# A change to a kernel

A Trainium2 kernel in raw Bass. Each change is traced through the code before it is run; then its result is given, and at the end why.

## The reference

~~~python
import numpy as np
import jax
import jax.numpy as jnp
def _softmax(x, axis=-1):
    return jax.nn.softmax(x, axis=axis)
def _gelu(x):
    return jax.nn.gelu(x, approximate=True)
def _silu(x):
    return jax.nn.silu(x)
def _sigmoid(x):
    return jax.nn.sigmoid(x)
def _layernorm(x, axis=-1, eps=1e-05):
    m = jnp.mean(x, axis=axis, keepdims=True)
    v = jnp.var(x, axis=axis, keepdims=True)
    return (x - m) / jnp.sqrt(v + eps)
def _scatter_add(tgt, idx, src, axis=0):
    return tgt.at[idx].add(src)
def _segment_sum(src, seg, n):
    return jax.ops.segment_sum(src, seg, n)
kernel_name = 'mk_adj_preln_d2_adj_r2_860890'
def setup_inputs(seed: int=0):
    np.random.seed(seed)
    _w = jnp.asarray
    def _rec_inputs():
        import jax
        import jax.numpy as jnp
        _gk = jax.random.key(seed)
        x = -0.0002928 + 1 * jax.random.normal(jax.random.fold_in(_gk, 1), (2048, 256), jnp.float32)
        _a = jax.random.bernoulli(jax.random.fold_in(_gk, 2), 0.0078125, (2048, 2048))
        _a = jnp.logical_or(_a, jnp.swapaxes(_a, -1, -2))
        _a = jnp.logical_or(_a, jnp.eye(2048, dtype=bool))
        _af = _a.astype(jnp.float32)
        _af = _af * jax.random.uniform(jax.random.fold_in(_gk, 3), (2048, 2048), jnp.float32, 0.05, 1)
        adj = _af
        return (x, adj)
    x, adj = _rec_inputs()
    def _L0_gnn_setup():
        import jax, jax.numpy as jnp
        import numpy as np
        N, IN_DIM, OUT_DIM = (4096, 256, 256)
        ALPHA = 0.2
        EPS = 1e-09
        key = jax.random.key(seed)
        k1, k2, k3, k4, k5 = jax.random.split(key, 5)
        feat = jax.random.normal(k1, (N, IN_DIM), dtype=jnp.float32)
        counting_attn = jax.random.uniform(k2, (N, N), dtype=jnp.float32)
        W = jax.random.normal(k3, (IN_DIM, OUT_DIM), dtype=jnp.float32) / np.sqrt(IN_DIM)
        attn_l = jax.random.normal(k4, (OUT_DIM, 1), dtype=jnp.float32) * 0.1
        attn_r = jax.random.normal(k5, (OUT_DIM, 1), dtype=jnp.float32) * 0.1
        return {'feat': feat, 'counting_attn': counting_attn, 'W': W, 'attn_l': attn_l, 'attn_r': attn_r}
    _L0_gnn_all = _L0_gnn_setup()
    _L0_gnn_in = {k: v for k, v in _L0_gnn_all.items() if k in ('W', 'attn_l', 'attn_r')}
    del _L0_gnn_all
    def _L1_gnn_setup():
        import jax, jax.numpy as jnp
        import numpy as np
        N, D_IN, D_ATTN, STEPS, P_NUC, TAU = (2048, 256, 64, 2, 0.9, 1.0)
        LN_EPS = 1e-05
        def _xavier(key, shape):
            fan_in, fan_out = (shape[-2], shape[-1])
            lim = np.sqrt(6.0 / (fan_in + fan_out))
            return jax.random.uniform(key, shape, jnp.float32, -lim, lim)
        def _adj_from_feats(Xa, W1, W2, W3):
            Q = Xa @ W1
            K = Xa @ W3
            logits = Q @ W2 @ K.T / TAU
            idx = jnp.argsort(-logits, axis=1)
            vals = jnp.take_along_axis(logits, idx, axis=1)
            csum = jnp.cumsum(jax.nn.softmax(vals, axis=1), axis=1)
            k_i = jnp.sum(csum < P_NUC, axis=1) + 1
            ranks = jnp.arange(logits.shape[1])[None, :]
            keep_sorted = ranks < k_i[:, None]
            inv = jnp.argsort(idx, axis=1)
            keep = jnp.take_along_axis(keep_sorted, inv, axis=1)
            masked = jnp.where(keep, logits, -jnp.inf)
            return jax.nn.softmax(masked, axis=1)
        key = jax.random.key(seed)
        ks = jax.random.split(key, 9)
        return {'X': jax.random.normal(ks[0], (N, D_IN), jnp.float32), 'S': jax.random.uniform(ks[1], (N, N), jnp.float32), 'W1': _xavier(ks[2], (D_IN, D_ATTN)), 'W2': _xavier(ks[3], (D_ATTN, D_ATTN)), 'W3': _xavier(ks[4], (D_IN, D_ATTN)), 'U1': _xavier(ks[5], (STEPS, D_IN, D_IN)), 'U2': _xavier(ks[6], (STEPS, D_IN, D_IN)), 'U3': _xavier(ks[7], (STEPS, D_IN, D_IN)), 'gamma': jnp.ones((D_IN,), jnp.float32), 'beta': jnp.zeros((D_IN,), jnp.float32)}
    _L1_gnn_all = _L1_gnn_setup()
    _L1_gnn_in = {k: v for k, v in _L1_gnn_all.items() if k in ('W1', 'W2', 'W3', 'U1', 'U2', 'U3', 'gamma', 'beta')}
    del _L1_gnn_all
    return {'x': x, 'adj': adj, 'L0_gnn_W': _L0_gnn_in['W'], 'L0_gnn_attn_l': _L0_gnn_in['attn_l'], 'L0_gnn_attn_r': _L0_gnn_in['attn_r'], 'L1_gnn_W1': _L1_gnn_in['W1'], 'L1_gnn_W2': _L1_gnn_in['W2'], 'L1_gnn_W3': _L1_gnn_in['W3'], 'L1_gnn_U1': _L1_gnn_in['U1'], 'L1_gnn_U2': _L1_gnn_in['U2'], 'L1_gnn_U3': _L1_gnn_in['U3'], 'L1_gnn_gamma': _L1_gnn_in['gamma'], 'L1_gnn_beta': _L1_gnn_in['beta']}
def reference(x, adj, L0_gnn_W, L0_gnn_attn_l, L0_gnn_attn_r, L1_gnn_W1, L1_gnn_W2, L1_gnn_W3, L1_gnn_U1, L1_gnn_U2, L1_gnn_U3, L1_gnn_gamma, L1_gnn_beta):
    import jax
    import jax.numpy as jnp
    def _L0_gnn_ref(feat, counting_attn, W, attn_l, attn_r):
        import jax, jax.numpy as jnp
        import numpy as np
        N, IN_DIM, OUT_DIM = (4096, 256, 256)
        ALPHA = 0.2
        EPS = 1e-09
        h = feat @ W
        a1 = h @ attn_l
        a2 = h @ attn_r
        a = jax.nn.leaky_relu(a1 + a2.T, ALPHA)
        a = a - jnp.max(a, axis=1, keepdims=True)
        nomi = jnp.exp(a) * counting_attn
        deno = jnp.sum(nomi, axis=1, keepdims=True)
        a_nor = nomi / (deno + EPS)
        ret = jax.nn.elu(a_nor @ h)
        return ret
    def _L1_gnn_ref(X, S, W1, W2, W3, U1, U2, U3, gamma, beta):
        import jax, jax.numpy as jnp
        import numpy as np
        N, D_IN, D_ATTN, STEPS, P_NUC, TAU = (2048, 256, 64, 2, 0.9, 1.0)
        LN_EPS = 1e-05
        def _xavier(key, shape):
            fan_in, fan_out = (shape[-2], shape[-1])
            lim = np.sqrt(6.0 / (fan_in + fan_out))
            return jax.random.uniform(key, shape, jnp.float32, -lim, lim)
        def _adj_from_feats(Xa, W1, W2, W3):
            Q = Xa @ W1
            K = Xa @ W3
            logits = Q @ W2 @ K.T / TAU
            idx = jnp.argsort(-logits, axis=1)
            vals = jnp.take_along_axis(logits, idx, axis=1)
            csum = jnp.cumsum(jax.nn.softmax(vals, axis=1), axis=1)
            k_i = jnp.sum(csum < P_NUC, axis=1) + 1
            ranks = jnp.arange(logits.shape[1])[None, :]
            keep_sorted = ranks < k_i[:, None]
            inv = jnp.argsort(idx, axis=1)
            keep = jnp.take_along_axis(keep_sorted, inv, axis=1)
            masked = jnp.where(keep, logits, -jnp.inf)
            return jax.nn.softmax(masked, axis=1)
        n = X.shape[0]
        S = S + jnp.eye(n, dtype=X.dtype)
        Rf = S / jnp.clip(S.sum(axis=1, keepdims=True), 1e-12)
        Rb = S / jnp.clip(S.sum(axis=0), 1e-12)[:, None]
        Xf, Xb, Xa = (X, X, X)
        Z = jnp.zeros_like(X)
        for s in range(STEPS):
            A = _adj_from_feats(Xa, W1, W2, W3)
            Xf = Rf @ Xf
            Xb = Rb @ Xb
            Xa = A @ Xa
            Z = Z + (Xf @ U1[s] + Xb @ U2[s] + Xa @ U3[s])
        Y = X + Z
        mu = Y.mean(axis=-1, keepdims=True)
        var = Y.var(axis=-1, keepdims=True)
        return (Y - mu) / jnp.sqrt(var + LN_EPS) * gamma + beta
    h = jnp.maximum(_layernorm(x, axis=-1), 0.0)
    x = x + _L0_gnn_ref(h, adj, L0_gnn_W, L0_gnn_attn_l, L0_gnn_attn_r)
    h = jnp.maximum(_layernorm(x, axis=-1), 0.0)
    x = x + _L1_gnn_ref(h, adj, L1_gnn_W1, L1_gnn_W2, L1_gnn_W3, L1_gnn_U1, L1_gnn_U2, L1_gnn_U3, L1_gnn_gamma, L1_gnn_beta)
    return x
_drawn_inputs = setup_inputs
def setup_inputs(seed=0):
    import zlib
    import numpy as np
    out = dict(_drawn_inputs(seed))
    spreads = {'L1_gnn_gamma': (1.0, 0.2), 'L1_gnn_beta': (0.0, 0.1)}
    factors = {}
    for name, (base, spread) in spreads.items():
        noise = np.random.default_rng([zlib.crc32(name.encode()), seed]).standard_normal(out[name].shape)
        drawn = base * np.exp(spread * noise) if base else spread * noise
        out[name] = jnp.asarray(drawn.astype(out[name].dtype))
    for name, factor in factors.items():
        out[name] = (out[name] * factor).astype(out[name].dtype)
    return out
~~~

## The kernel

This version passes the check below. Parts that the changes do not touch are left out, as marked.

~~~python
import concourse.bass as bass
import concourse.mybir as mybir
from concourse.alu_op_type import AluOpType as ALU
N = 2048
D = 256
DA = 64
P = 128
NT = N // P
KD = D // P
BANK = 512
NQ = N // BANK
ALPHA = 0.2
EPS_ATT = 1e-9
EPS_LN = 1e-5
P_NUC = 0.9
LOG2_RANGE = 15.0
STEPS = 20
RATIO = [2.0 ** (LOG2_RANGE / 2 ** (k + 1)) for k in range(STEPS)]
LOW_END = (1 - P_NUC) / N * (1 - 1e-5)
COARSE = (5, 8)
FINE = (9, 12)
LIFTS = (2, 4)
MARGIN = 1 + 1e-6
SLOTS = 4
SEG = 64
NSEG = N // SEG
NC = 8 * NSEG
SIDE_FIRST = (4, 3)
FIRST_BETWEEN = ((1, 1, 3, 0), (0, 0, 0, 3))
EARLY = (4, 1)
LIFTS_BEFORE = ({"mix": 1, "spread": 1, "use_mix": 1, "use_spread": 1}, {"mix": 1, "second": 4})
PLACES = ((3, 3, 16), (0, 0, 8))
CHECK_EARLY = 2
H2_FIRST = 6
OUT_PARTS = ((0, NT // 2 - 1), (NT // 2 - 1, NT - 2), (NT - 2, NT))
def staggered(items):
    tasks = []
    for i in range(len(items) + 2):
        for lag, what in enumerate(("", "turn_", "use_")):
            if 0 <= i - lag < len(items):
                kind, t = items[i - lag]
                tasks.append((what + kind, t))
    return tasks
def order_of_step(step):
    side = [("spread" if step == 0 else "second", t) for t in range(NT)]
    first, side = side[:SIDE_FIRST[step]], side[SIDE_FIRST[step]:]
    first = staggered(first) if step == 0 else first
    tasks = []
    if step == 0:
        tasks += [("xt", q) for q in range(6)] + [("gk", 0), ("gk", 1), ("xt", 6), ("xt", 7), ("gk", 2), ("gk", 3)]
    for t, n in zip(range(SLOTS), FIRST_BETWEEN[step]):
        tasks += [("logits", t)] + first[:n]
        first = first[n:]
    tasks += first
    for a in range(0, NT, 2):
        logits = [("logits", t + SLOTS) for t in (a, a + 1) if t + SLOTS < NT]
        mixes = [("mix", a), ("mix", a + 1)]
        now, side = side[:2], side[2:]
        for logit in logits[:1]:
            tasks.insert(len(tasks) - EARLY[step], logit)
        tasks += [("flip", a), ("flip", a + 1)] + logits[1:]
        if step == 0:
            if a == NT - 2:
                tasks += mixes + [("turn_" + k, t) for k, t in mixes] + [("next_gk", NQ - 1)]
                tasks += [("use_" + k, t) for k, t in mixes]
            else:
                tasks += staggered(mixes + now)
            if a == NT - 4:
                tasks += [("next_gk", q) for q in range(NQ - 1)]
        else:
            tasks += mixes[:1] + now[:1] + mixes[1:] + now[1:]
    assert not side
    return tasks
ORDER = [order_of_step(0), order_of_step(1)]
def scalar_order(step):
    tasks, lifts = [], []
    order = list(ORDER[step])
    for t in range(0, NT - SLOTS, 2):
        order.remove(("logits", t + SLOTS))
        order.insert(order.index(("flip", t)) + 1, ("logits", t + SLOTS))
    for kind, t in order:
        if kind in LIFTS_BEFORE[step]:
            for _ in range(LIFTS_BEFORE[step][kind]):
                if lifts:
                    tasks.append(lifts.pop(0))
                    if lifts and lifts[0][0] == "steer":
                        tasks.append(lifts.pop(0))
        if kind == "flip" and t % 2 == 0:
            tasks += lifts
            lifts = []
        tasks.append((kind, t))
        if kind == "logits" and t % 2 and t > 1:
            q = t // 2
            tasks.append(("lift_from", q))
# ... lines 95 to 97 left out
def coarse_units(q, coarse, first):
    units = [("begin", q)]
    for k in range(first, coarse):
        units += [("probe", 2 * q, k), ("probe", 2 * q + 1, k)]
        units += [("compare", q, k), ("factor", q, k), ("move", q, k)]
    return units
def search_units(step):
    coarse, lifts = COARSE[step], LIFTS[step]
    pairs = NT // 2
    units = [("max", 0), ("max", 1)]
    ahead = coarse_units(0, coarse, 0)
    units += ahead[:6] + [("max", 2)] + ahead[6:11] + [("max", 3)] + ahead[11:]
    for q in range(pairs):
        units += [("collect", 2 * q), ("collect", 2 * q + 1), ("resolve", q)]
# ... lines 112 to 116 left out
        before, check, after = PLACES[step]
# ... lines 118 to 121 left out
    def __init__(self, sem):
        self.sem, self.n = sem, 0
    def on(self, ins, by=1):
        self.n += by
        ins.then_inc(self.sem, by)
        return self.n
def build(nc, x, adj, W, attn_l, attn_r, W1, W2, W3, U1, U2, U3, gamma, beta, out):
    from contextlib import ExitStack
    f32 = mybir.dt.float32
    ACT = mybir.ActivationFunctionType
    AX = mybir.AxisListType.X
    adjT_dram = nc.dram_tensor("adjT_scratch", [NT, P, NT * P], f32, kind="Internal").ap()
    x1_dram = nc.dram_tensor("x1_scratch", [P, NT * D], f32, kind="Internal").ap()
    rows = lambda ap: ap.rearrange("(t p) d -> p t d", p=P)
    with ExitStack() as ctx:
        def sb(name, shape):
            return ctx.enter_context(nc.sbuf_tensor(name, shape, f32))
        def sem(name):
            return ctx.enter_context(nc.semaphore(name))
# ... lines 141 to 143 left out
        XT = sb("XT", [P, KD, N])
# ... lines 145 to 186 left out
        lost_any = ctx.enter_context(nc.sbuf_tensor("lost_any", [P, NT], mybir.dt.int32))
        arena = sb("arena", [P, 33792])
        at = [0]
        def view(words):
            v = arena[:, at[0]:at[0] + words]
            at[0] += words
            return v
# ... lines 194 to 210 left out
        lifted = ctx.enter_context(nc.sbuf_tensor("lifted", [P, 4 * D], f32))
# ... lines 212 to 215 left out
        at[0] = 0
        V = view(NT * 2 * D).rearrange("p (t d) -> p t d", t=NT)
        V3 = view(NT * D).rearrange("p (t d) -> p t d", t=NT)
        GT = view(N)
        KT = view(N // 2)
        E = view(SLOTS * N).rearrange("p (s n) -> p s n", s=SLOTS)
        AT = view(2 * N).rearrange("p (s n) -> p s n", s=2)
        ST = view(2 * N).rearrange("p (s n) -> p s n", s=2)
        nat = view(2 * D).rearrange("p (s n) -> p s n", s=2)
        natT = view(2 * D).rearrange("p (s n) -> p s n", s=2)
        yA = view(2 * 2 * D).rearrange("p (s n) -> p s n", s=2)
        x1r = arena[:, 0:NT * D]
        top8, sum2, sum4 = (st6[:].rearrange("p a b -> p (a b)")[:, 32 * i:32 * i + 32].rearrange("p (s n) -> p s n", s=2)
                            for i in range(3))
        cut = yt
        gam = arena[:, NT * D:NT * D + D]
        bet = arena[:, NT * D + D:NT * D + 2 * D]
        nth, aim, above, signs, rest, nlift0, nlift1, side_of = off1, off2, deno, rden, sm, sm2, rsum, csum
        junk = mbuf[:].bitcast(mybir.dt.uint8).rearrange("p (s n) -> p s n", s=2)
        junk2 = ctx.enter_context(nc.sbuf_tensor("junk2", [P, 2, NC], mybir.dt.uint8))
        Lp = ctx.enter_context(nc.psum_tensor("Lp", [P, NQ, BANK], f32))
        pr = ctx.enter_context(nc.psum_tensor("pr", [P, 2, BANK], f32))
        tr = ctx.enter_context(nc.psum_tensor("tr", [P, 2, BANK], f32))
# ... lines 239 to 251 left out
        exp_set = sem("exp_set")
        att_set = sem("att_set")
        rsum_set = sem("rsum_set")
        colacc_set = sem("colacc_set")
        adjq_full, adjq_free = sem("adjq_full"), sem("adjq_free")
        attq_full, attq_free = sem("attq_full"), sem("attq_free")
        tr_full, tr_free = sem("tr_full"), sem("tr_free")
        pr_full, pr_free = sem("pr_full"), sem("pr_free")
        l_full, l_free = sem("l_full"), sem("l_free")
        max_set = sem("max_set")
        keep_set = sem("keep_set")
        lift_set = sem("lift_set")
        lost_set, any_set = sem("lost_set"), sem("any_set")
        slow_done = sem("slow_done")
        rz_set = sem("rz_set")
        ym_set, ee_set, x1_set = sem("ym_set"), sem("ee_set"), sem("x1_set")
        y_set = sem("y_set")
        eye_set = sem("eye_set")
        inv_set = sem("inv_set")
        xb_set = sem("xb_set")
        out_set = sem("out_set")
        vec_done, act_done, pool_done = sem("vec_done"), sem("act_done"), sem("pool_done")
        TR_H = 0
        TR_W1 = TR_H + NT // 2
        TR_X = TR_W1 + 1
        PR_WL = 0
        PR_A2 = PR_WL + 1
        PR_W12 = PR_A2 + NQ
        PR_H2 = PR_W12 + 1
        PR_Y = PR_H2 + NT
        PR_CS = PR_Y + NT
        PR_GK = PR_CS + 1
        Y_KINDS = (("use_mix", "use_spread"), ("mix", "second"))
        uses = {"xt": (1, 0, 0), "gk": (0, 2, 0), "next_gk": (0, 2, 0), "logits": (0, 0, 0), "flip": (4, 0, 0), "mix": (0, 1, 0), "turn_mix": (1, 0, 0), "use_mix": (0, 1, 1),
                "spread": (0, 1, 0), "turn_spread": (1, 0, 0), "use_spread": (0, 2, 1), "second": (0, 1, 1)}
        TRU, PRU, YU = {}, {}, {}
        ntr, npr, ny = TR_X, PR_GK, 0
        for step in range(2):
            for kind, t in ORDER[step]:
                key = (step, kind, t)
                TRU[key], PRU[key], YU[key] = ntr, npr, ny
                a, b, c = uses[kind] if (step == 0 or kind != "mix") else (0, 1, 1)
                ntr, npr, ny = ntr + a, npr + b, ny + c
        GK_DONE = [PRU[(0, "gk", NQ - 1)] + 2, PRU[(0, "next_gk", NQ - 1)] + 2]
        LN_PARTS = ((0, NT), (0, NT - 4), (NT - 4, NT), (0, NT - 2), (NT - 2, NT))
        items = [(k, t) for k, t in ORDER[0] if k in ("mix", "spread")]
        y_parts = [(s, k, t) for s in range(2) for k, t in ORDER[s] if k in Y_KINDS[s]]
        panels = [(s, k, t) for s in range(2) for k, t in ORDER[s] if k in ("spread", "second")]
        CHECK_BEFORE, seen = [], 0
        for s in range(2):
            for kind, t in ORDER[s]:
                if kind == "flip" and t % 2 == 0:
                    seen = s * NT // 2 + t // 2 + 1
                    for m in range(max(0, len(CHECK_BEFORE) - CHECK_EARLY), len(CHECK_BEFORE)):
                        CHECK_BEFORE[m] = seen
                if kind in Y_KINDS[s]:
                    CHECK_BEFORE.append(seen)
        block = ctx.enter_context(nc.Block())
        @block.sync
        def _(sp):
            sp.dma_start(We[:, :, 0:D], rows(W)).then_inc(w0_in, 16)
            for i, a in enumerate((attn_l, attn_r)):
                sp.dma_start(albc[:, i, :],
                             a.rearrange("d o -> o d").to_broadcast([P, D])).then_inc(w0_in, 16)
            for i in range(4):
                part = slice(i * NT // 4, (i + 1) * NT // 4)
                sp.dma_start(Xb[:, part, :], rows(x)[:, part, :]).then_inc(x_in[i], 16)
            def load_adj(t):
                if t >= 3:
                    u = t - 2
                    sp.wait_ge(att_set, u)
                    sp.wait_ge(rsum_set, u)
                    sp.wait_ge(colacc_set, u)
                    sp.wait_ge(adjq_full, 4 * u)
                sp.dma_start(adjn[:, t % 3, :], adj[t * P:(t + 1) * P, :]).then_inc(adj_in[t % 3], 16)
            load_adj(0)
            sp.dma_start(W1s[:], rows(W1)).then_inc(w1_in, 16)
            sp.dma_start(W2s[:], W2).then_inc(w1_in, 16)
            for i in range(2):
                sp.dma_start(W3s[:, :, i, :], rows(W3)).then_inc(w1_in, 16)
            for s in range(2):
                sp.dma_start(U12s[:, :, s, 0:D], rows(U1[s])).then_inc(w1_in, 16)
                sp.dma_start(U12s[:, :, s, D:2 * D], rows(U2[s])).then_inc(w1_in, 16)
                sp.dma_start(U3s[:, :, s * D:(s + 1) * D], rows(U3[s])).then_inc(w1_in, 16)
            load_adj(1)
            load_adj(2)
            for t in range(NT):
                sp.wait_ge(eye_set, t + 1)
                sp.dma_start(adjT_dram[t], adjT[:, t % 2, :]).then_inc(adjT_out[t % 2], 16)
                if t + 3 < NT:
                    load_adj(t + 3)
            sp.wait_ge(x1_set, NT)
            sp.dma_start(x1_dram, Xb[:].rearrange("p t d -> p (t d)")).then_inc(x1_out, 16)
            for s in range(2):
                sp.wait_ge(adjT_out[s], 16 * NT // 2)
            sp.wait_ge(h_set, 2 * NT)
            sp.wait_ge(pr_free, PR_CS + 1)
            for n, panel in enumerate(panels):
                if n >= 2:
                    sp.wait_ge(pr_full, PRU[panels[n - 2]] + 1)
                sp.dma_start(ST[:, n % 2, :], adjT_dram[panel[2]]).then_inc(st_in[n % 2], 16)
            sp.wait_ge(pr_full, PRU[panels[-1]] + 1)
            sp.wait_ge(x1_out, 16)
            sp.dma_start(gam, gamma.rearrange("(o d) -> o d", o=1).to_broadcast([P, D])).then_inc(x1_in, 16)
            sp.dma_start(bet, beta.rearrange("(o d) -> o d", o=1).to_broadcast([P, D])).then_inc(x1_in, 16)
            sp.dma_start(x1r, x1_dram).then_inc(x1_in, 16)
            for first, end in OUT_PARTS:
                sp.wait_ge(out_set, end)
                sp.dma_start(rows(out)[:, first:end, :], Xb[:, first:end, :]).then_inc(y_out, 16)
            sp.wait_ge(y_out, 16 * len(OUT_PARTS))
        @block.gpsimd
        def _(pool):
            done = Tally(pool_done)
            n = done.on(nc.gpsimd.memset(ident[:], 0.0))
            nc.gpsimd.memset(ones[:], 1.0).then_inc(consts_set, 1)
            pool.wait_ge(pool_done, n)
            nc.gpsimd.affine_select(out=ident[:], in_=ident[:], compare_op=ALU.not_equal, fill=1.0, base=0,
                                    pattern=[[-1, P]], channel_multiplier=1).then_inc(consts_set, 1)
            for t in range(NT):
                pool.wait_ge(adj_in[t % 3], 16 * (t // 3 + 1))
                if t == 0:
                    nc.gpsimd.tensor_copy(colacc[:], adjn[:, 0, :]).then_inc(colacc_set, 1)
                else:
                    pool.wait_ge(colacc_set, t)
                    nc.gpsimd.tensor_tensor(out=colacc[:], in0=colacc[:], in1=adjn[:, t % 3, :],
                                            op=ALU.add).then_inc(colacc_set, 1)
                pool.wait_ge(adjq_free, 4 * (t + 1))
                own = adjT[:, t % 2, t * P:(t + 1) * P]
                nc.gpsimd.tensor_tensor(out=own, in0=own, in1=ident[:], op=ALU.add).then_inc(eye_set, 1)
            pool.wait_ge(x1_out, 16)
            pool.wait_ge(h_set, 2 * NT)
            n = done.on(nc.gpsimd.tensor_copy(Xb[:], Xn[:]))
            checks = 0
            for m, (s, kind, t) in enumerate(y_parts):
                while checks < CHECK_BEFORE[m]:
                    pool.wait_ge(lost_set, checks + 1)
                    one = slice(checks, checks + 1)
                    nc.gpsimd.partition_all_reduce(lost_any[:, one], lost_pair[:, one], P,
                                                   bass.bass_isa.ReduceOp.max).then_inc(any_set, 1)
                    checks += 1
                    if checks == NT:
                        pool.wait_ge(x1_in, 48)
                        for t in range(NT):
                            nc.gpsimd.tensor_tensor(out=x1r[:, t * D:(t + 1) * D], in0=x1r[:, t * D:(t + 1) * D],
                                                    in1=bet, op=ALU.add).then_inc(xb_set, 1)
                pool.wait_ge(pool_done, n)
                pool.wait_ge(pr_free, PRU[(s, kind, t)] + 1)
                halves = 1 if kind in ("mix", "use_mix") else 2
                for i in range(halves):
                    add = nc.gpsimd.tensor_tensor(out=Xb[:, t, :], in0=Xb[:, t, :],
                                                  in1=yA[:, m % 2, i * D:(i + 1) * D], op=ALU.add)
                    if i < halves - 1:
                        n = done.on(add)
                        pool.wait_ge(pool_done, n)
                add.then_inc(y_set, 1)
                if m + 1 < len(y_parts):
                    pool.wait_ge(y_set, m + 1)
        @block.scalar
        def _(act):
            done = Tally(act_done)
            def copy(out_, in_, scale=1.0):
                return nc.scalar.activation(out_, in_, ACT.Copy, scale=scale)
            def roots(n):
                a, b = LN_PARTS[n]
                act.wait_ge(var_set, n + 1)
                nc.scalar.activation(sd[:, a:b], ve[:, a:b], ACT.Sqrt).then_inc(sqrt_set, 1)
            def normalise(t):
                nc.scalar.activation(Xn[:, t, :], Xb[:, t, :], ACT.Relu, bias=nmr[:, t:t + 1],
                                     scale=rstd[:, t:t + 1]).then_inc(h_set, 1)
            def flipped(n, q):
                act.wait_ge(tr_full, n + 1)
                copy(XT[:, :, q * 2 * P:(q + 1) * 2 * P],
                     tr[:, n % 2, :].rearrange("p (c n) -> p c n", c=KD)).then_inc(tr_free, 1)
            def a2_row(q):
                n = PR_A2 + q
                act.wait_ge(pr_full, n + 1)
                copy(a2bc[:, q * BANK:(q + 1) * BANK], pr[:, n % 2, :]).then_inc(pr_free, 1)
            def h2_rows(t):
                n = PR_H2 + t
                act.wait_ge(pr_full, n + 1)
                copy(h2[:, t, 0:D], pr[:, n % 2, 0:D]).then_inc(pr_free, 1)
# ... lines 433 to 446 left out
            act.wait_ge(tr_full, TR_W1 + 1)
            copy(W1T, tr[0:DA, TR_W1 % 2, 0:D]).then_inc(tr_free, 1)
            act.wait_ge(pr_full, PR_W12 + 1)
            w12 = pr[:, PR_W12 % 2, 0:KD * DA].rearrange("p (c n) -> p c n", c=KD)
            copy(W12[:, :, 0, :], w12)
            copy(W12[:, :, 1, :], w12).then_inc(pr_free, 1)
            def weights(t):
                if t >= 2:
                    act.wait_ge(attq_full, 4 * (t - 1))
                if t == 0:
                    act.wait_ge(pr_free, PR_A2 + NQ)
                    act.wait_ge(nm_set, 1)
                nc.scalar.activation(att[:, t % 2, :], a2bc[:], ACT.Exp, bias=off1[:, t:t + 1])
                nc.scalar.activation(att2[:, t % 2, :], a2bc[:], ACT.Exp, bias=off2[:, t:t + 1],
                                     scale=ALPHA).then_inc(exp_set, 1)
            def adj_rows(t):
                act.wait_ge(adj_in[t % 3], 16 * (t // 3 + 1))
                if t >= 2:
                    act.wait_ge(rsum_set, t - 1)
                nc.scalar.activation(junk[:, t % 2, :], adjn[:, t % 3, :], ACT.Copy,
                                     accum_out=rsum[:, t:t + 1]).then_inc(rsum_set, 1)
            def elu_exp(t):
                act.wait_ge(ym_set, t + 1)
                nc.scalar.activation(tA[:, t % 2, :], tA[:, t % 2, :], ACT.Exp).then_inc(ee_set, 1)
# ... lines 471 to 501 left out
            for step in range(2):
                moved = 0
                for task in scalar_order(step):
                    kind, t = task[0], task[1]
                    if kind in ("lift_from", "lift", "steer"):
# ... lines 507 to 514 left out
                        if kind == "lift":
                            e = E[:, t % SLOTS, :]
                            act.wait_ge(act_done, max(moved, done.n - 1))
                            done.on(nc.scalar.activation(lifted[:, 0, :], e, ACT.Relu, bias=nth[:, t:t + 1],
                                                         accum_out=above[:, t:t + 1]))
                            act.wait_ge(act_done, max(moved, done.n - 1))
                            done.on(nc.scalar.activation(lifted[:, 1, :], e, ACT.Sign, bias=nth[:, t:t + 1],
                                                         accum_out=signs[:, t:t + 1]))
# ... lines 523 to 560 left out
                    if kind in ("gk", "next_gk"):
# ... lines 562 to 570 left out
                        part = slice(half * DA, (half + 1) * DA)
                        copy(KT[part, col * BANK:(col + 1) * BANK], pr[part, (v + 1) % 2, :]).then_inc(pr_free, 1)
                    if kind == "logits":
                        if g == 0:
# ... lines 575 to 581 left out
                    if kind == "flip":
                        for q in range(4):
                            act.wait_ge(tr_full, u + q + 1)
                            copy(AT[:, t % 2, q * BANK:(q + 1) * BANK], tr[:, (u + q) % 2, :]).then_inc(tr_free, 1)
                    if kind == "spread" or kind == "mix" and step == 0:
                        k = items.index((kind, t))
# ... lines 588 to 590 left out
                        copy(nat[:, k % 2, :], pr[:, v % 2, 0:D],
                             rz[:, t:t + 1] if kind == "mix" else 1.0).then_inc(pr_free, 1)
                    if kind in ("turn_mix", "turn_spread"):
                        k = items.index((kind[5:], t))
                        act.wait_ge(tr_full, u + 1)
                        where = XT[:, :, t * P:(t + 1) * P] if kind == "turn_mix" else \
                            natT[:, k % 2, :].rearrange("p (c n) -> p c n", c=KD)
                        copy(where, tr[:, u % 2, 0:D].rearrange("p (c n) -> p c n", c=KD)).then_inc(tr_free, 1)
                    if kind in Y_KINDS[step] and m >= 2:
                        act.wait_ge(y_set, m - 1)
# ... lines 601 to 628 left out
        def _(pe):
            pe.wait_ge(consts_set, 2)
            def ring(free, n, depth=2):
                if n >= depth:
                    pe.wait_ge(free, n - depth + 1)
            def flip_rows(base, h_base, q):
                n = base + q
                pe.wait_ge(h_set, h_base + 2 * q + 2)
                ring(tr_free, n)
                for i in range(2):
                    for c in range(KD):
                        last = nc.tensor.transpose(tr[:, n % 2, (2 * c + i) * P:(2 * c + i + 1) * P],
                                                   Xn[:, 2 * q + i, c * P:(c + 1) * P], ident[:])
                last.then_inc(tr_full, 1)
            def a2_row(q):
                n = PR_A2 + q
                pe.wait_ge(wl_set, 2)
                pe.wait_ge(tr_free, TR_H + 2 * q + 2)
                ring(pr_free, n)
                for c in range(KD):
                    last = nc.tensor.matmul(pr[:, n % 2, :], wrb[:, c, :], XT[:, c, q * BANK:(q + 1) * BANK],
                                            start=c == 0, stop=c == KD - 1)
                last.then_inc(pr_full, 1)
            pe.wait_ge(wl_set, 1)
            for c in range(KD):
                last = nc.tensor.matmul(pr[:, PR_WL % 2, c * P:(c + 1) * P], wlb[:, c, :], ident[:],
# ... lines 655 to 661 left out
            a2_row(3)
            pe.wait_ge(w1_in, 16 * 10)
            ring(tr_free, TR_W1)
            for c in range(KD):
                last = nc.tensor.transpose(tr[0:DA, TR_W1 % 2, c * P:(c + 1) * P], W1s[:, c, :], ident[:])
            last.then_inc(tr_full, 1)
            pe.wait_ge(tr_free, TR_W1 + 1)
            ring(pr_free, PR_W12)
            for c in range(KD):
# ... lines 671 to 680 left out
            def adj_flip(t, q):
                n = 4 * t + q
                if n < 2:
                    pe.wait_ge(tr_free, TR_W1 + 1)
                pe.wait_ge(adj_in[t % 3], 16 * (t // 3 + 1))
                ring(adjq_free, n)
                for i in range(4):
                    j = (4 * q + i) * P
                    last = nc.tensor.transpose(tr[:, n % 2, i * P:(i + 1) * P], adjn[:, t % 3, j:j + P], ident[:])
                last.then_inc(adjq_full, 1)
            def att_flips(t):
                pe.wait_ge(att_set, t + 1)
                for q in range(4):
                    n = 4 * t + q
                    ring(attq_free, n, 4)
                    for i in range(4):
                        j = (4 * q + i) * P
                        last = nc.tensor.transpose(Lp[:, q, i * P:(i + 1) * P], att[:, t % 2, j:j + P], ident[:])
                    last.then_inc(attq_full, 1)
            def product(n, panel, right, width):
                ring(pr_free, n)
                for j in range(NT):
                    last = nc.tensor.matmul(pr[:, n % 2, 0:width], panel[:, j * P:(j + 1) * P], right[:, j, 0:width],
                                            start=j == 0, stop=j == NT - 1)
                last.then_inc(pr_full, 1)
            for q in range(4):
                adj_flip(0, q)
            att_flips(0)
            for t in range(NT):
                if 0 < t < NT - 1:
                    att_flips(t + 1)
                n = PR_Y + t
                pe.wait_ge(attq_free, 4 * (t + 1))
                if t == 0:
                    pe.wait_ge(pr_free, PR_Y)
                ring(pr_free, n)
                for j in range(NT):
                    if t + 1 < NT and j % 4 == 2:
                        adj_flip(t + 1, j // 4)
                    last = nc.tensor.matmul(pr[:, n % 2, 0:D], attT[:, t % 2, j * P:(j + 1) * P], h2[:, j, 0:D],
                                            start=j == 0, stop=j == NT - 1)
                last.then_inc(pr_full, 1)
                if t == 0:
                    att_flips(1)
            pe.wait_ge(adjq_free, 4 * NT)
            pe.wait_ge(colacc_set, NT)
            ring(pr_free, PR_CS)
            for j in range(NT):
                last = nc.tensor.matmul(pr[:, PR_CS % 2, j:j + 1], colacc[:, j * P:(j + 1) * P], ones[:, 0:1],
                                        start=True, stop=True)
            last.then_inc(pr_full, 1)
            np_ = [0]
            for step in range(2):
                for kind, t in ORDER[step]:
                    key = (step, kind, t)
                    u, v = TRU[key], PRU[key]
                    g = step * NT + t
                    if kind == "xt":
                        flip_rows(u - t, NT, t)
                    if kind in ("gk", "next_gk"):
                        pe.wait_ge(tr_free, TRU[(0, "xt", 2 * t + 1)] + 1 if kind == "gk" else TRU[(0, "turn_mix", 4 * t + 3)] + 1)
                        for i, w in enumerate((W12, W3s)):
                            ring(pr_free, v + i)
                            for c in range(KD):
                                last = nc.tensor.matmul(pr[:, (v + i) % 2, :], w[:, c, :, :].rearrange("p a b -> p (a b)"),
                                                        XT[:, c, t * BANK:(t + 1) * BANK],
                                                        start=c == 0, stop=c == KD - 1)
                            last.then_inc(pr_full, 1)
                    if kind == "logits":
                        if g:
                            pe.wait_ge(l_free, g)
                        if t == 0:
                            pe.wait_ge(pr_free, GK_DONE[step])
                        for q in (0, 2, 1, 3):
                            part = slice(q // 2 * DA, (q // 2 + 1) * DA)
                            last = nc.tensor.matmul(Lp[:, q, :], GT[part, t * P:(t + 1) * P],
                                                    KT[part, q % 2 * BANK:(q % 2 + 1) * BANK],
                                                    start=True, stop=True)
                        last.then_inc(l_full, 1)
                    if kind == "flip":
                        pe.wait_ge(keep_set, g + 1)
                        for q in range(4):
                            ring(tr_free, u + q)
                            for i in range(4):
                                j = (4 * q + i) * P
                                last = nc.tensor.transpose(tr[:, (u + q) % 2, i * P:(i + 1) * P],
                                                           E[:, t % SLOTS, j:j + P], ident[:])
                            last.then_inc(tr_full, 1)
                    if kind == "mix":
                        pe.wait_ge(tr_free, TRU[(step, "flip", t)] + 4)
                        product(v, AT[:, t % 2, :], V3 if step else Xn, D)
                    if kind == "spread":
                        pe.wait_ge(st_in[np_[0] % 2], 16 * (np_[0] // 2 + 1))
                        product(v, ST[:, np_[0] % 2, :], Xn, D)
                        np_[0] += 1
                    if kind == "second":
                        pe.wait_ge(pr_free, PRU[(0, "use_spread", NT - 1)] + 2)
                        pe.wait_ge(st_in[np_[0] % 2], 16 * (np_[0] // 2 + 1))
                        product(v, ST[:, np_[0] % 2, :], V, 2 * D)
                        np_[0] += 1
                    if kind in ("turn_mix", "turn_spread"):
                        product_key = (0, kind[5:], t)
                        k = items.index(product_key[1:])
                        pe.wait_ge(pr_free, PRU[product_key] + 1)
                        ring(tr_free, u)
                        for c in range(KD):
                            last = nc.tensor.transpose(tr[:, u % 2, c * P:(c + 1) * P], nat[:, k % 2, c * P:(c + 1) * P],
                                                       ident[:])
                        last.then_inc(tr_full, 1)
                    if kind in ("use_mix", "use_spread"):
                        turn = "turn_" + kind[4:]
                        k = items.index((kind[4:], t))
                        pe.wait_ge(tr_free, TRU[(0, turn, t)] + 1)
                        for s in range(1 if kind == "use_mix" else 2):
                            ring(pr_free, v + s)
                            for c in range(KD):
                                if kind == "use_mix":
                                    left, right = XT[:, c, t * P:(t + 1) * P], U3s[:, c, :]
                                else:
                                    left, right = natT[:, k % 2, c * P:(c + 1) * P], U12s[:, c, s, :]
                                last = nc.tensor.matmul(pr[:, (v + s) % 2, :], left, right,
# ... lines 802 to 804 left out
        def _(dve):
            done = Tally(vec_done)
            def link(ins):
                done.on(ins)
                dve.wait_ge(vec_done, done.n)
            def stats(tiles, ready=None):
                for t in tiles:
                    if ready:
                        ready(t)
                    n = done.on(nc.vector.bn_stats(st6[:, t, :], Xb[:, t, :]))
                    if t > tiles[0]:
                        dve.wait_ge(vec_done, n - 1)
                        n = done.on(nc.vector.bn_aggr(mv[:, t - 1, :], st6[:, t - 1, :]))
                dve.wait_ge(vec_done, done.n)
                link(nc.vector.bn_aggr(mv[:, tiles[-1], :], st6[:, tiles[-1], :]))
            def scales(n, shift=True):
                a, b = LN_PARTS[n]
                part = slice(a, b)
                nc.vector.tensor_scalar(out=ve[:, part], in0=mv[:, part, 1], scalar1=EPS_LN, scalar2=None,
                                        op0=ALU.add).then_inc(var_set, 1)
                dve.wait_ge(sqrt_set, n + 1)
                link(nc.vector.reciprocal(y0[:, part], sd[:, part]))
# ... lines 827 to 831 left out
                if shift:
                    nc.vector.scalar_tensor_tensor(out=nmr[:, part], in0=mv[:, part, 0], scalar=-1.0,
                                                   in1=rstd[:, part], op0=ALU.mult, op1=ALU.mult).then_inc(norm_set, 1)
            dve.wait_ge(w0_in, 48)
            for i in range(2):
# ... lines 837 to 865 left out
            def elu_parts(t):
                n = PR_Y + t
                dve.wait_ge(pr_full, n + 1)
                if t >= 2:
                    dve.wait_ge(ee_set, t - 1)
                nc.vector.tensor_scalar(out=tA[:, t % 2, :], in0=pr[:, n % 2, 0:D], scalar1=rden[:, t:t + 1],
                                        scalar2=0.0, op0=ALU.mult, op1=ALU.min).then_inc(ym_set, 1)
                nc.vector.tensor_scalar(out=tB[:, t % 2, :], in0=pr[:, n % 2, 0:D], scalar1=rden[:, t:t + 1],
                                        scalar2=0.0, op0=ALU.mult, op1=ALU.max).then_inc(pr_free, 1)
            def residual(t):
                dve.wait_ge(ee_set, t + 1)
                dve.wait_ge(pr_free, PR_Y + t + 1)
                link(nc.vector.scalar_tensor_tensor(out=tB[:, t % 2, :], in0=tA[:, t % 2, :], scalar=-1.0,
                                                    in1=tB[:, t % 2, :], op0=ALU.add, op1=ALU.add))
                nc.vector.tensor_tensor(out=Xb[:, t, :], in0=Xb[:, t, :], in1=tB[:, t % 2, :],
                                        op=ALU.add).then_inc(x1_set, 1)
                dve.wait_ge(x1_set, t + 1)
                stats(range(t, t + 1))
# ... lines 884 to 920 left out
            def bisect(i, first, unread, rows_of):
                two = slice(2 * i, 2 * i + 2)
                with dve.Fori(first, STEPS, 1) as k:
# ... lines 924 to 932 left out
                    nc.vector.tensor_scalar(out=fs[:, two], in0=cs[:, two], scalar1=ups[:, bass.ds(k, 1)],
                                            scalar2=downs[:, bass.ds(k, 1)], op0=ALU.mult,
                                            op1=ALU.add).then_inc(slow_done, 1)
                    dve.wait_ge(slow_done, 4)
                    nc.vector.tensor_tensor(out=th[:, two], in0=th[:, two], in1=fs[:, two],
                                            op=ALU.mult).then_inc(slow_done, 1)
                    dve.wait_ge(slow_done, 5)
            def take(i, flags):
                two = slice(2 * i, 2 * i + 2)
                dve.sem_clear(slow_done)
                nc.vector.tensor_scalar(out=fs[:, two], in0=flags[:, two], scalar1=0.0, scalar2=None,
                                        op0=ALU.is_equal).then_inc(slow_done, 1)
                dve.wait_ge(slow_done, 1)
                nc.vector.tensor_tensor(out=cut[:, two], in0=cut[:, two], in1=fs[:, two],
                                        op=ALU.mult).then_inc(slow_done, 1)
                dve.wait_ge(slow_done, 2)
                nc.vector.tensor_tensor(out=cut[:, two], in0=cut[:, two], in1=th[:, two],
                                        op=ALU.max).then_inc(slow_done, 1)
                dve.wait_ge(slow_done, 3)
            def whole_rows(i):
                two = slice(2 * i, 2 * i + 2)
                dve.sem_clear(slow_done)
                nc.vector.tensor_scalar(out=Ts[:, two], in0=Zs[:, two], scalar1=P_NUC, scalar2=None,
                                        op0=ALU.mult).then_inc(slow_done, 1)
                nc.vector.tensor_scalar(out=th[:, two], in0=Zs[:, two], scalar1=LOW_END * RATIO[0], scalar2=None,
                                        op0=ALU.mult).then_inc(slow_done, 1)
                dve.wait_ge(slow_done, 2)
                bisect(i, 0, lambda t: junk[:, t % 2, :], lambda t: E[:, t % SLOTS, :])
                take(i, lost)
# ... lines 962 to 964 left out
            for step in range(2):
                coarse = COARSE[step]
                probed, compared, factored, moved = {}, {}, {}, {}
                for unit in search_units(step):
# ... lines 969 to 985 left out
                    if kind == "probe":
                        e = E[:, i % SLOTS, :]
                        dve.wait_ge(vec_done, max(moved[i // 2], junk_free[i % 2]))
                        probed[i // 2] = junk_free[i % 2] = done.on(nc.vector.scalar_tensor_tensor(
                            out=junk[:, i % 2, :], in0=e, scalar=th[:, i:i + 1], in1=e, op0=ALU.is_gt, op1=ALU.mult,
                            accum_out=Ms[:, i:i + 1]))
                    if kind == "fine":
                        c = cand[:, i % 2, :]
                        dve.wait_ge(vec_done, max(moved[i // 2], junk2_free[i % 2]))
                        probed[i // 2] = junk2_free[i % 2] = done.on(nc.vector.scalar_tensor_tensor(
                            out=junk2[:, i % 2, :], in0=c, scalar=th[:, i:i + 1], in1=c, op0=ALU.is_gt, op1=ALU.mult,
# ... lines 997 to 1013 left out
                    if kind == "collect":
# ... lines 1015 to 1021 left out
                        for half in range(2):
                            e = E[:, i % SLOTS, half * N // 2:(half + 1) * N // 2]
                            dve.wait_ge(vec_done, max(junk_free))
                            masked = done.on(nc.vector.scalar_tensor_tensor(
                                out=mbuf[:], in0=e, scalar=hi[:, i:i + 1], in1=e, op0=ALU.is_le, op1=ALU.mult,
# ... lines 1027 to 1046 left out
                    if kind == "finish":
# ... lines 1048 to 1088 left out
                        for t in (2 * i, 2 * i + 1):
                            c = cand[:, t % 2, :]
                            junk2_free[t % 2] = done.on(nc.vector.scalar_tensor_tensor(
                                out=junk2[:, t % 2, :], in0=c, scalar=cut[:, t:t + 1], in1=c, op0=ALU.is_ge,
                                op1=ALU.mult, accum_out=Ms[:, t:t + 1]))
                        dve.wait_ge(vec_done, max(junk2_free))
                        link(nc.vector.scalar_tensor_tensor(out=eighth[:, two], in0=Ms[:, two], scalar=MARGIN,
                                                            in1=Ts[:, two], op0=ALU.mult, op1=ALU.is_lt))
# ... lines 1097 to 1099 left out
                    if kind == "check":
# ... lines 1101 to 1103 left out
                        with dve.If(any_lost > 0):
                            dve.wait_ge(vec_done, max(cut_set, *junk2_free))
                            bisect(i, FINE[step], lambda t: junk2[:, t % 2, :], lambda t: cand[:, t % 2, :])
                            take(i, eighth)
                            with dve.If(any_lost > 1):
                                dve.wait_ge(vec_done, max(junk_free))
                                whole_rows(i)
                    if kind == "keep":
# ... lines 1112 to 1118 left out
            def finished(n):
                a, b = LN_PARTS[n]
                stats(range(a, b), lambda t: dve.wait_ge(y_set, YU[(1, "mix", t)] + 1))
                scales(n, shift=False)
                dve.wait_ge(x1_in, 48)
                for t in range(a, b + 1):
# ... lines 1125 to 1128 left out
                    if t > a:
                        dve.wait_ge(xb_set, t)
                        dve.wait_ge(vec_done, n - (t < b))
                        nc.vector.scalar_tensor_tensor(
                            out=Xb[:, t - 1, :], in0=Xb[:, t - 1, :], scalar=rstd[:, t - 1:t],
                            in1=x1r[:, (t - 1) * D:t * D], op0=ALU.mult, op1=ALU.add).then_inc(out_set, 1)
            finished(3)
            finished(4)
_INS = ["x", "adj", "L0_gnn_W", "L0_gnn_attn_l", "L0_gnn_attn_r", "L1_gnn_W1", "L1_gnn_W2", "L1_gnn_W3",
        "L1_gnn_U1", "L1_gnn_U2", "L1_gnn_U3", "L1_gnn_gamma", "L1_gnn_beta"]
def kernel(**inputs):
# ... lines 1140 to 1144 left out
    for name in _INS:
        a = np.ascontiguousarray(inputs[name])
        arrays[f"in_{name}"] = a
        args.append(nc.dram_tensor(f"in_{name}", a.shape, mybir.dt.from_np(a.dtype), kind="ExternalInput").ap())
    out = nc.dram_tensor("out", (N, D), mybir.dt.float32, kind="ExternalOutput").ap()
# ... lines 1150 to 1153 left out
~~~

## The check

Each version is built for the chip and then run in the instruction-level simulator with its race detector on. The run must end, and the outputs must be finite and agree with the reference within bounds. A version can fail by a data race, a semaphore race, a deadlock, NaN or inf, wrong values, a read of memory that it has not written, or a refusal by the build. The simulator fills memory that was never written with NaN and refuses most reads of bytes that still belong to an earlier tile.

## Change 1, to the kernel above

~~~diff
--- before.py
+++ after.py
@@ -25,10 +25,10 @@
 SEG = 64
 NSEG = N // SEG
 NC = 8 * NSEG
-SIDE_FIRST = (4, 3)
-FIRST_BETWEEN = ((1, 1, 3, 0), (0, 0, 0, 3))
-EARLY = (4, 1)
-LIFTS_BEFORE = ({"mix": 1, "spread": 1, "use_mix": 1, "use_spread": 1}, {"mix": 1, "second": 4})
+SIDE_FIRST = (4, 4)
+FIRST_BETWEEN = ((1, 1, 3, 0), (0, 0, 0, 4))
+EARLY = (2, 1)
+LIFTS_BEFORE = ({"mix": 1, "spread": 1, "use_mix": 1, "use_spread": 1}, {"mix": 1, "second": 3})
 PLACES = ((3, 3, 16), (0, 0, 8))
 CHECK_EARLY = 2
 H2_FIRST = 6
@@ -282,7 +282,8 @@
         PR_CS = PR_Y + NT
         PR_GK = PR_CS + 1
         Y_KINDS = (("use_mix", "use_spread"), ("mix", "second"))
-        uses = {"xt": (1, 0, 0), "gk": (0, 2, 0), "next_gk": (0, 2, 0), "logits": (0, 0, 0), "flip": (4, 0, 0), "mix": (0, 1, 0), "turn_mix": (1, 0, 0), "use_mix": (0, 1, 1),
+        uses = {"xt": (1, 0, 0), "gk": (0, 2, 0), "next_gk": (0, 2, 0), "logits": (0, 0, 0), "flip": (4, 0, 0),
+                "mix": (0, 1, 0), "turn_mix": (1, 0, 0), "use_mix": (0, 1, 1),
                 "spread": (0, 1, 0), "turn_spread": (1, 0, 0), "use_spread": (0, 2, 1), "second": (0, 1, 1)}
         TRU, PRU, YU = {}, {}, {}
         ntr, npr, ny = TR_X, PR_GK, 0
@@ -297,15 +298,17 @@
         items = [(k, t) for k, t in ORDER[0] if k in ("mix", "spread")]
         y_parts = [(s, k, t) for s in range(2) for k, t in ORDER[s] if k in Y_KINDS[s]]
         panels = [(s, k, t) for s in range(2) for k, t in ORDER[s] if k in ("spread", "second")]
-        CHECK_BEFORE, seen = [], 0
+        CHECK_BEFORE, seen, sides = [], 0, 0
         for s in range(2):
             for kind, t in ORDER[s]:
                 if kind == "flip" and t % 2 == 0:
                     seen = s * NT // 2 + t // 2 + 1
-                    for m in range(max(0, len(CHECK_BEFORE) - CHECK_EARLY), len(CHECK_BEFORE)):
+                    for m in range(len(CHECK_BEFORE) - min(CHECK_EARLY, sides), len(CHECK_BEFORE)):
                         CHECK_BEFORE[m] = seen
+                    sides = 0
                 if kind in Y_KINDS[s]:
                     CHECK_BEFORE.append(seen)
+                    sides += kind in ("use_spread", "second")
         block = ctx.enter_context(nc.Block())
         @block.sync
         def _(sp):
@@ -391,9 +394,9 @@
                     checks += 1
                     if checks == NT:
                         pool.wait_ge(x1_in, 48)
-                        for t in range(NT):
-                            nc.gpsimd.tensor_tensor(out=x1r[:, t * D:(t + 1) * D], in0=x1r[:, t * D:(t + 1) * D],
-                                                    in1=bet, op=ALU.add).then_inc(xb_set, 1)
+                        for i in range(NT):
+                            part = x1r[:, i * D:(i + 1) * D]
+                            nc.gpsimd.tensor_tensor(out=part, in0=part, in1=bet, op=ALU.add).then_inc(xb_set, 1)
                 pool.wait_ge(pool_done, n)
                 pool.wait_ge(pr_free, PRU[(s, kind, t)] + 1)
                 halves = 1 if kind in ("mix", "use_mix") else 2
@@ -738,7 +741,8 @@
                     if kind == "xt":
                         flip_rows(u - t, NT, t)
                     if kind in ("gk", "next_gk"):
-                        pe.wait_ge(tr_free, TRU[(0, "xt", 2 * t + 1)] + 1 if kind == "gk" else TRU[(0, "turn_mix", 4 * t + 3)] + 1)
+                        whole = ("xt", 2 * t + 1) if kind == "gk" else ("turn_mix", 4 * t + 3)
+                        pe.wait_ge(tr_free, TRU[(0,) + whole] + 1)
                         for i, w in enumerate((W12, W3s)):
                             ring(pr_free, v + i)
                             for c in range(KD):
~~~

### Trace

1. The hunks, in order.
 - Constants: `SIDE_FIRST` step 1 goes from 3 to 4, `FIRST_BETWEEN` step 1 from 3 to 4, `EARLY` step 0 from 4 to 2, and `LIFTS_BEFORE` step 1 "second" from 4 to 3. These reorder tasks on PE and ScalarE. They also shift the pr ring indices and the y-part order.
 - `uses`: the line is split, with the same keys and tuples.
 - `CHECK_BEFORE`: early checks are limited by `sides`, which moves GpSimd waits on `lost_set`.
 - GpSimd: the inner loop variable `t` becomes `i`, with a view `part`. It touches `x1r`, `bet` and `xb_set`.
 - PE: the gk wait is written through `whole`.

2. Step 1 order. `first` is second 0..3 and `side` is second 4..15. The list starts L0 L1 L2 L3, second 0, 1, 2, 3. The between counts sum to 4, so none is lost. Block a=0 inserts L4 one task from the end, before second 3, then has flip 0, flip 1, L5, mix 0, second 4, mix 1, second 5. Block a=6 takes second 10 and 11. Block a=10 takes second 14 and 15. Blocks 12 and 14 hold flips and mixes only. `assert not side` holds because 12 tasks fill 6 blocks.

3. Step 0 order. The staggered start is unchanged in content: sp0, sp1, t0, sp2, t1, u0, sp3, t2, u1, t3, u2, u3. L4 now goes before u2 instead of before u1. In a middle block the tail is use_mix a+1, turn y, use x, use y. The next even logit now follows turn y. Blocks 12 and 14 have no such insertion, since 16 is not below `NT`.

4. Can the later logit close a cycle? The tasks it now follows need ScalarE copies and, through `act.wait_ge(y_set, m - 1)`, earlier y parts. The parts held by the next pair's early check are use x and use y, which come after the logit on PE. The use_mix part before them is not held. ScalarE order is unaffected, because `scalar_order` removes the even logits and reinserts them after `("flip", t)`. PE still issues the logit before that flip. The visible waits form no cycle; the DVE placement of "max" for later pairs is in lines left out.

5. PSUM after the move. `Lp` is rewritten only after `pe.wait_ge(l_free, g)`, and logits occur in rising g in both orders. The tr and pr indices come from `TRU` and `PRU`, rebuilt from the same `ORDER`, and PE's `ring` waits use them. Parities on the printed ScalarE lines come from the same u and v. Banks therefore alternate consistently.

6. Lifts. In a step 1 block the pops are mix 1, second 3, mix 1, second 3, totalling 8; before they were 10. `LIFTS[1]` is 4. If each round is two lifts and one steer, 8 pops take all of them, since a steer is popped with its lift. The lines that fill the list are left out. Any remainder is flushed at the next even flip by `tasks += lifts`, so none vanishes. Pair 1 gets up to 12 pops over seconds 0..3. Could the flush come too late? The lifts of pair q enter in block 2q-4 (for pair 1, before block 0) and flush at flip 2q-2, before flip 2q, the first flip of pair q.

7. `CHECK_BEFORE`, by hand. At step 0 flip 0, four use_spreads precede, so `sides`=4 and the last two parts get 1. Before each of flips 2..12, `sides`=2 and the last two parts are raised. At step 0 flip 14, `sides`=0; `range(len, len)` is empty and the value 8 starts at use_mix 14. At step 1 flip 0, `sides`=4 and seconds 2 and 3 get 9. At step 1 flip 14, `sides`=0, so 16 starts at mix 14. Values never fall.

8. Does holding seconds 2 and 3 on `lost_set` 9 deadlock? ScalarE at second 3, part m, needs `y_set` m-1, that is parts up to second 1, which are not held. Logits 0..3 and the lifts before second 3 are already issued, so the search of step 1's pair 0 can proceed. In a middle block the held parts are the last mix and second, and the last second again waits only on the part before that mix.

9. Does the later check deadlock at flip 14? GpSimd reaches check 16 after the part of mix 13, which needs flips 12 and 13 and so pair 6's keep. GpSimd already did that pair's check before the parts of block 10's end. Nothing printed makes mix 13 depend on flip 14. The step 0 case with use_mix 13 is alike. DVE's exact unit order is partly left out.

10. The clobbered `t`. Before the change, `for t in range(NT)` left t=15 for the following `PRU[(s, kind, t)]` and `Xb[:, t, :]`. The old order put second 15 there, so 15 was already right. Under the new order the part is mix 14, where a leftover 15 would be wrong. The new code loops with `i`, so t stays 14. The later `for i in range(halves)` resets i itself. `part` is a fresh name in this function and has the same operands.

11. `x1r` aliases `arena[:, 0:4096]`, inside V (8192 words); gam and bet at 4096..4607 are inside V too. SP loads them after `pr_full` of `panels[-1]`, which is second 15, now in block 10. Every reader of V is a "second" and second 15 is the last; mixes read V3. PE matmuls complete in program order by the Trainium skill's TensorE page, so all V reads have ended. GpSimd waits `x1_in` 48 before adding, and DVE waits `xb_set`.

12. ST panels. `panels` follows the new order and t still runs 0..15. Slot n%2 reloads after `PRU[panels[n - 2]] + 1`, and PE waits `st_in` with its own count `np_` in the same order. Second 3 still has the wait on use_spread 15's `pr_free`, so V is filled.

13. `finished` waits only `YU[(1, "mix", t)] + 1`, so is second t always earlier? Second a+4 and a+5 lie in block a, and seconds 0..3 precede block 0. Each is before mix t, so `Xb[:, t, :]` has both parts. GpSimd adds are ordered by `y_set` and `pool_done`.

14. gk. `(0,) + ("xt", 2t+1)` and `(0, "turn_mix", 4t+3)` equal the old keys. next_gk 2 needs turn_mix 11 from block 10. next_gk 3 follows turn_mix 15. Step 0's last logits are in block 10, before any next_gk.

15. Weighing. The riskiest new access is the add into `Xb[:, 14, :]` straight after check 16, closed by the `for i in range(NT)` rename. Next come early-check cycles, closed by `min(CHECK_EARLY, sides)` and by `y_set` m-1. The residual doubt lies in unseen search and lift lines. The forecast is that the kernel passes.

Verdict before the run: it passes the check (chance of passing: 90 in 100).

### Result

The version passed the check.

## Why change 1 passed

A near version gave wrong values:

~~~text
output 0 (2048, 256): relative error 7.551e-02 (under 2e-2 is asked for); farthest at (1854, 204): 3.768563747406006 for 1.7462376356124878
~~~

From that version to this one:

~~~diff
--- before.py
+++ after.py
@@ -395,7 +395,7 @@
                     if checks == NT:
                         pool.wait_ge(x1_in, 48)
-                        for t in range(NT):
-                            nc.gpsimd.tensor_tensor(out=x1r[:, t * D:(t + 1) * D], in0=x1r[:, t * D:(t + 1) * D],
-                                                    in1=bet, op=ALU.add).then_inc(xb_set, 1)
+                        for i in range(NT):
+                            part = x1r[:, i * D:(i + 1) * D]
+                            nc.gpsimd.tensor_tensor(out=part, in0=part, in1=bet, op=ALU.add).then_inc(xb_set, 1)
                 pool.wait_ge(pool_done, n)
                 pool.wait_ge(pr_free, PRU[(s, kind, t)] + 1)
~~~

Change 1 puts second 15 in the block of flip 10, so at step 1's flip 14 `sides` is 0 and no earlier part is raised to 16. GpSimd therefore reaches `checks == NT` while it handles the part of mix 14. The lines after that block still use `t`: `PRU[(s, kind, t)]` and `Xb[:, t, :]`. The rename to `for i in range(NT)` keeps `t` at 14; the later `for i in range(halves)` sets `i` anew.

The near version loops with `t` and leaves it at 15. It waits for mix 15's `pr_free`, then adds mix 14's row block from `yA[:, m % 2, ...]` into `Xb[:, 15, :]`. Tile 14 lacks its mix and tile 15 gets a foreign one. The farthest element, row 1854, lies in tile 14 (1792 to 1919). The wait does not hang: ScalarE at mix 15 needs `y_set` only at `m - 1`, which the parts before mix 14 supply.

In the kernel before change 1, second 15 stood in the block of flip 12, and `CHECK_EARLY` raised it and mix 13 to 16. The block ran at second 15, where a leftover 15 was already right. The deciding rule is Python's: a loop variable keeps its last value. It comes from the code.

The trace in hindsight. The forecast was right. Step 10 decided it: it placed the sixteenth check at mix 14 and saw that the old loop left 15 there, harmless only while second 15 was the part. Step 7 gave the count behind it.

Recounted: the 8 against 10 pops, the 12 pops for pair 1, the values 1, 8, 9 and 16 of `CHECK_BEFORE`, and `x1r` within V's 8192 words.

Step 6 assumed how the lift list is filled, and steps 4 and 9 leaned on the DVE order; those lines are left out. The pass settles, for the simulator, that the printed order does not deadlock and that the early lifts suffice. The chip was not run.

To carry over. When a change reorders a schedule, find which loop trip now meets a one-time inner block, and check whether an inner loop there overwrites the outer variable that later lines read.
